# A change to a kernel

A Trainium2 kernel in raw Bass. Each change is traced through the code before it is run; then its result is given, and at the end why.

## The inputs

From the reference program:

~~~python
kernel_name = 'mk_vit_tower_cls_d1_tok_img256_3e24b0'
~~~

The reference program's inputs, by name, type and shape:

~~~text
x: float32 [32, 256, 64, 64]
cls_tok: float32 [1, 1, 256]
L0_tok_ln_q_w: float32 [256]
L0_tok_ln_q_b: float32 [256]
L0_tok_Wq: float32 [256, 256]
L0_tok_ln_kv_w: float32 [256]
L0_tok_ln_kv_b: float32 [256]
L0_tok_Wkv: float32 [512, 256]
L0_tok_proj_w: float32 [256, 256]
L0_tok_proj_b: float32 [256]
L0_attn_W_ih: float32 [256, 256]
L0_attn_W_hh: float32 [256, 256]
L0_attn_b_ih: float32 [256]
L0_attn_b_hh: float32 [256]
L0_ffn_router_w: float32 [8, 256]
L0_ffn_w1: float32 [8, 256, 256]
L0_ffn_b1: float32 [8, 256]
L0_ffn_w2: float32 [8, 256, 256]
L0_ffn_b2: float32 [8, 256]
~~~

## The kernel

This version passes the check below. Parts that the changes do not touch are left out, as marked.

~~~python
from contextlib import ExitStack
import concourse.bass as bass
from concourse import mybir
P = 128
F32 = mybir.dt.float32
F16 = mybir.dt.float16
ALU = mybir.AluOpType
ACT = mybir.ActivationFunctionType
X = mybir.AxisListType.X
B, C, IMG, STRIDE = 32, 256, 64, 4
HEADS, E = 8, 8
NPIX = STRIDE * STRIDE
D = C // HEADS
CC = C // P
TOKS = (IMG // STRIDE) ** 2
UNITS = B * TOKS // P
HALVES = TOKS // P
GP = P // NPIX
G = P // GP
PIX = P * NPIX
XBUF = 4
PT = 64
WSC = 64.0
# ... lines 24 to 30 left out
        self.two = k % 2
    def count(self, per, plus):
        return self.j * (self.width * per) + (self.k * per + plus)
class Unit(Turn):
    width = XBUF
    def __init__(self, j, k):
        super().__init__(j, k)
        self.x = k % XBUF
    def before(self, n=1):
        return Unit(self.j, self.k - n)
class Chunk(Turn):
    width = 2
    def __init__(self, j, k, last=False):
        super().__init__(j, k)
        self.last = last
# ... lines 46 to 51 left out
def wait(eng, sem, unit, per, plus):
    v = unit.count(per, plus)
    if isinstance(v, int) and v <= 0:
        return
    eng.wait_ge(sem, v)
def wait_all(eng, waits):
    values = [(sem, unit.count(per, plus)) for sem, unit, per, plus in waits]
    for _, v in values:
        eng.compute_val(v)
    for sem, v in values:
        if not isinstance(v, int) or v > 0:
# ... lines 63 to 79 stand in the diff
    ctx = ExitStack()
    with ctx:
        def sb(name, shape, dt=F32):
# ... lines 83 to 85 left out
        ident = sb("ident", [P, P])
# ... lines 87 to 101 left out
        pj_s = sb("pj_s", [P, CC, C])
        ih_s = sb("ih_s", [P, CC, C])
        hh_s = sb("hh_s", [P, CC, C])
        qb_row = sb("qb_row", [P, C])
        cvec = sb("cvec", [P, C])
        wk_st = sb("wk_st", [P, HEADS, C], F16)
        eps_c = sb("eps_c", [P, 1])
        held = sb("held", [P, 1])
        half_neg = sb("half_neg", [P, G])
# ... lines 111 to 113 left out
        def sa(name, shape, dt=F32):
            return stage_a.enter_context(nc.sbuf_tensor(name, shape, dt))
# ... lines 116 to 120 left out
        rc = [sa(f"rc{i}", [P, C]) for i in range(XBUF)]
# ... lines 122 to 126 left out
        qsT = sa("qsT", [P, HEADS, P], F16)
        u_s = [sa(f"u{i}", [P, CC, HEADS, P]) for i in range(2)]
# ... lines 129 to 132 left out
        sc2 = sa("sc2", [P, G, HEADS])
# ... lines 134 to 138 left out
        pr = sa("pr", [P, GP, NPIX])
        pc = sa("pc", [P, G, HEADS])
# ... lines 141 to 143 left out
        pdl = sa("pdl", [P, G, HEADS, GP], F16)
# ... lines 145 to 149 left out
        v_e = sa("v_e", [P, G])
        rs_px = [sa(f"rs_px{i}", [P, G]) for i in range(2)]
        qst = sa("qst", [P, 6])
        qmv = sa("qmv", [P, 2])
        qve = sa("qve", [P, 1])
# ... lines 155 to 161 stand in the diff
        h_rs = sa("h_rs", [P, 1])
        xn = sa("xn", [P, C])
        xnT = sa("xnT", [P, CC, P + 1])
        hT = [sa(f"hT{i}", [P, CC, P + 1]) for i in range(2)]
# ... lines 166 to 172 stand in the diff
            z_low pc_split tx_free
            rT_ps q_ps qs_ps u_ps xT_ps s_ps c_ps pt_ps z_ps a_ps at_ps pj_ps nt_ps h_ps ht_ps
            rT_done xT_done u_done z_done ag_done agT_done ex_done xnT_done hT_done
            q_stat q_var q_done q_split qsT_done st_done px_var s_masked s_summed sc_done c_max c_sub
            p_sum p_rec p_done pc_done h_done h_stat h_var xn_done h2_done h2_out""".split()
        s = {n: sem(n) for n in names}
        x_in = [s["x0_in"], s["x1_in"], s["x2_in"], s["x3_in"]]
        stage_wk = x_s[1][:, :, :].rearrange("p c (h n) -> p (c h) n", n=C)[:, 0:HEADS, :]
        stage_wk32 = x_s[1][:, :, :].rearrange("p c (h n) -> p (c h) n", n=C)[:, HEADS:2 * HEADS, :]
# ... lines 182 to 213 left out
        def load_x(sp, u, ahead):
# ... lines 215 to 217 left out
            if not (isinstance(t.j, int) and t.j * XBUF + t.k < 0):
                wait_all(sp, [(s["xT_ps"], t, 8, 8), (s["s_ps"], t, 2, 2), (s["r_done"], t, 1, 1)])
            k = (u.k + ahead) % XBUF
            sp.dma_start(x_s[k][:, :, :], xg[n]).then_inc(x_in[k], 16)
        def wait_x(eng, u):
            eng.wait_ge(x_in[u.x], u.j * 16 + (u.k // XBUF + 1) * 16)
        @block.sync
        def _(sp):
            sp.dma_start(x_s[0][:, :, :], xg[0]).then_inc(x_in[0], 16)
            sync_prep(sp)
            sp.dma_start(x_s[3][:, :, :], xg[3]).then_inc(x_in[3], 16)
            sp.wait_ge(s["w_ready_dve"], 1)
# ... lines 230 to 245 stand in the diff
        @block.gpsimd
        def _(pool):
            pool.memset(avg[:, :], 1.0 / C).then_inc(s["avg_set"], 1)
            pool.memset(half_neg[:, :], -0.5).then_inc(s["avg_set"], 1)
            pool.memset(eps_c[:, :], EPS).then_inc(s["avg_set"], 1)
            for i in range(2):
                pool.memset(hT[i][:, :, :], 0.0).then_inc(s["avg_set"], 1)
            pool.memset(xnT[:, :, :], 0.0).then_inc(s["avg_set"], 1)
            pool.wait_ge(s["avg_set"], 6)
            pool.wait_ge(s["cls_dve"], 3)
            pool.tensor_tensor(crs, cve, half_neg[0:B, 0:1], ALU.pow).then_inc(s["cls_pool"], 1)
            STEPS = CC * P // PT
            def pooling(pool, u, c, q, q0):
                xv = x_s[u.x][:, c, :].rearrange("p (t n) -> p t n", n=NPIX)[:, q * PT:(q + 1) * PT, :]
                base = 3 * q0
                pool.tensor_tensor(add8[:, :, :], xv[:, :, 0:8], xv[:, :, 8:16], ALU.add).then_inc(s["pool_adds"], 1)
                wait(pool, s["pool_adds"], u, 3 * STEPS, base + 1)
                pool.tensor_tensor(add4[:, :, :], add8[:, :, 0:4], add8[:, :, 4:8], ALU.add).then_inc(s["pool_adds"], 1)
                wait(pool, s["pool_adds"], u, 3 * STEPS, base + 2)
                pool.tensor_tensor(add2[:, :, :], add4[:, :, 0:2], add4[:, :, 2:4], ALU.add).then_inc(s["pool_adds"], 1)
                wait(pool, s["pool_adds"], u, 3 * STEPS, base + 3)
                i = pool.tensor_tensor(r_s[u.two][:, c, q * PT:(q + 1) * PT], add2[:, :, 0], add2[:, :, 1], ALU.add)
                if q0 == STEPS - 1:
                    i.then_inc(s["r_done"], 1)
            def pool_part(pool, u, parts):
                for n in parts:
                    if n == 0:
                        wait_x(pool, u)
# ... lines 274 to 283 stand in the diff
                    wait(pool, s["qve_done"], u, 1, 1)
                    pool.tensor_tensor(q_rs[:, :], qve[:, :], half_neg[:, 0:1], ALU.pow).then_inc(s["q_rs_done"], 1)
                if back:
                    wait(pool, s["pc_split"], w, 2, 2)
                    for part, dst in ((pch, pdh), (pcl, pdl)):
                        pool.tensor_tensor(dst[:, :, :, :].rearrange("p g h t -> p (g h) t"),
# ... lines 290 to 316 stand in the diff
        def _(act):
            act.wait_ge(s["consts_in"], 16 * NCONST)
            act.wait_ge(s["avg_set"], 6)
            act.activation(rnn_b[:, 0:1], bih_c[:, 0:1], ACT.Identity, bias=bhh_c[:, 0:1]).then_inc(s["prep_act"], 1)
            act.activation(rnn_b[:, 1:2], bih_c[:, 1:2], ACT.Identity, bias=bhh_c[:, 1:2]).then_inc(s["prep_act"], 1)
            act.wait_ge(s["prep_pe"], 3)
            act.activation(vb_col, MI[0][:, 0:CC], ACT.Copy).then_inc(s["prep_act"], 1)
            act.wait_ge(s["cls_pe"], 1)
            act.activation(xnT[:, :, P:P + 1], MI[1][:, 0:CC * B].rearrange("p (c b) -> p c b", b=B)[:, :, 0:1],
                           ACT.Copy).then_inc(s["w_ready_act"], 1)
            def x_out(act, u, fills):
                for f in fills:
                    wait(act, s["xT_ps"], u, 8, f + 1)
                    act.activation(xTh[u.x][:, 2 * f:2 * f + 2, :],
                                   TX[f % 2][:, :].rearrange("p (g c) -> p g c", c=C), ACT.Copy).then_inc(s["xT_done"], 1)
            def z_out(act, w, fills):
                for f in fills:
                    wait(act, s["z_ps"], w, 4, f + 1)
# ... lines 335 to 385 stand in the diff
            over_slots(act, slot)
        @block.tensor
        def _(pe):
            mm = pe.matmul
# ... lines 390 to 392 left out
            for i, w in ((0, sq), (1, sv)):
                for c in range(CC):
                    last = mm(US[i][:, 0:C], avg[:, :], w[:, c, :], start=(c == 0), stop=(c == CC - 1))
# ... lines 396 to 415 left out
            def x_turn(pe, u, fills):
                for f in fills:
                    wait(pe, s["tx_free"], u, 8, f - 1)
                    for i in range(2):
                        g = 2 * f + i
                        for c in range(CC):
                            last = pe.transpose(TX[f % 2][:, i * C + c * P:i * C + (c + 1) * P],
                                                x_s[u.x][:, c, g * P:(g + 1) * P], ident[:, :])
                    last.then_inc(s["xT_ps"], 1)
            def weigh(pe, w, fills):
                for f in fills:
                    c, half = f // 2, f % 2
# ... lines 428 to 436 stand in the diff
                        g = half * 8 + i
                        o = bank[:, :, i * GP:(i + 1) * GP]
                        hi, lo = xTh[w.x][:, g, c * P:(c + 1) * P], xTl[w.x][:, g, c * P:(c + 1) * P]
                        mm(o, hi, pdh[:, g, :, :], start=True, stop=False)
                        mm(o, hi, pdl[:, g, :, :], start=False, stop=False)
                        last = mm(o, lo, pdh[:, g, :, :], start=False, stop=True)
                    last.then_inc(s["z_ps"], 1)
            def score(pe, v, quarter):
                f = quarter // 2
                if quarter == 0:
                    wait(pe, s["u_done"], v, 4, 4)
                if quarter % 2 == 0:
                    wait(pe, s["s_masked"], v, 2, f)
                for i in range(4 * (quarter % 2), 4 * (quarter % 2) + 4):
                    g = f * 8 + i
                    for c in range(CC):
                        last = mm(US[0][:, i * 64:(i + 1) * 64], x_s[v.x][:, c, g * P:(g + 1) * P],
# ... lines 454 to 500 stand in the diff
                    q16 = MI[1][:, :].bitcast(F16)
                    for h in range(HEADS):
# ... lines 503 to 516 stand in the diff
                        for c in range(CC):
                            wh, wl = wvh[:, c, h * D:(h + 1) * D], wvl[:, c, h * D:(h + 1) * D]
                            mm(o, zh[:, c, h, :], wh, start=(c == 0), stop=False)
# ... lines 520 to 578 stand in the diff
            n = [0]
            def chain(ins):
# ... lines 581 to 584 left out
            for c in range(CC):
                chain(dve.tensor_scalar(sq[:, c, :], raw_q[:, c, :], lq_w[:, c:c + 1], 1.0 / NPIX, ALU.mult, ALU.mult))
                chain(dve.tensor_scalar(sv[:, c, :], raw_v[:, c, :], lkv_w[:, c:c + 1], None, ALU.mult))
            for c in range(CC):
                chain(dve.tensor_scalar(bq_rep[:, c, :], ident[:, :], 0.0, lq_b[:, c:c + 1], ALU.mult, ALU.add))
            chain(dve.tensor_copy(ident16[:, :], ident[:, :]))
            dve.bn_stats(cst, cls_row[:, :]).then_inc(s["cls_dve"], 1)
# ... lines 592 to 594 left out
            dve.tensor_scalar(cve, cmv[:, 1:2], EPS, None, ALU.add).then_inc(s["cls_dve"], 1)
            dve.wait_ge(s["cls_pool"], 1)
            dve.tensor_scalar(cxn, cls_row[:, :], cmv[:, 0:1], crs, ALU.subtract, ALU.mult).then_inc(s["cls_dve"], 1)
# ... lines 598 to 616 left out
            dve.tensor_tensor(cvec[:, :], ZB[1][:, 0:C], projb_row[:, :], ALU.add).then_inc(s["w_ready_dve"], 1)
            def x_low(dve, u, fills):
                for f in fills:
                    wait(dve, s["xT_done"], u, 8, f + 1)
                    dve.tensor_tensor(xTl[u.x][:, 2 * f:2 * f + 2, :].rearrange("p g c -> p (g c)"), TX[f % 2][:, :],
                                      xTh[u.x][:, 2 * f:2 * f + 2, :].rearrange("p g c -> p (g c)"), ALU.subtract)
                    for i in range(2):
                        ins = dve.bn_stats(st[:, 2 * f + i, :], TX[f % 2][:, i * C:(i + 1) * C])
                    ins.then_inc(s["tx_free"], 1)
            def z_out_low(dve, w, fills):
                for f in fills:
                    wait(dve, s["z_done"], w, 4, f + 1)
                    c, half = f // 2, f % 2
                    dve.scalar_tensor_tensor(zl[:, c, :, half * 64:half * 64 + 64], ZB[f % 2][:, :].rearrange("p (h n) -> p h n", n=64),
                                             1.0 / WSC, zh[:, c, :, half * 64:half * 64 + 64], ALU.mult,
                                             ALU.subtract).then_inc(s["z_low"], 1)
            def unmask(dve, v, f):
                wait(dve, s["s_ps"], v, 2, f + 1)
                dve.tensor_tensor(sm[:, :, :], US[0][:, :].rearrange("p (a t) -> p a t", t=GP),
                                  mask[:, :].unsqueeze(1).to_broadcast([P, G // 2 * HEADS, GP]), ALU.mult).then_inc(s["s_masked"], 1)
# ... lines 637 to 644 stand in the diff
                    wait(dve, s["p_sum"], w, 1, 1)
                    dve.reciprocal(rden[:, :], den[:, :]).then_inc(s["p_rec"], 1)
                    wait(dve, s["p_rec"], w, 1, 1)
# ... lines 648 to 662 stand in the diff
                    wait(dve, s["pd_done"], w, 2, 0)
# ... lines 664 to 671 stand in the diff
                                             ALU.add).then_inc(s["q_done"], 1)
                    wait(dve, s["q_done"], u, 1, 1)
                    qv = q_s[:, :].rearrange("p (h d) -> p h d", d=D)
                    dve.tensor_copy(qs[:, :, 0, :], qv).then_inc(s["q_split"], 1)
                    wait(dve, s["q_split"], u, 3, 1)
# ... lines 677 to 717 stand in the diff
                    dve.tensor_reduce(mx[:, :], cv, X, ALU.max).then_inc(s["c_max"], 1)
# ... lines 719 to 731 stand in the diff
                    wait(dve, s["px_ve_done"], u, 2, 2)
                    dve.scalar_tensor_tensor(v_d[:, :], v_b[:, :], C / 4.0, v_b[:, :], ALU.mult, ALU.mult).then_inc(s["px_var"], 1)
                    wait(dve, s["px_var"], u, 3, 1)
                    dve.tensor_tensor(v_a[:, :], v_d[:, :], v_c[:, :], ALU.add).then_inc(s["px_var"], 1)
                    wait(dve, s["px_var"], u, 3, 2)
                    wait(dve, s["rs_px_done"], u, 1, 0)
                    dve.tensor_scalar(v_e[:, :], v_a[:, :], 1.0 / C, EPS, ALU.mult, ALU.add).then_inc(s["px_var"], 1)
            over_slots(dve, slot)
# ... lines 740 to 788 left out
        def _(sp):
# ... lines 790 to 802 left out
            def chunk(sp, ch):
                if ch.last:
                    wait(sp, s["y_done"], ch, YF, E + 1)
                    sp.dma_start(out[:, 0, :], acc[ch.two][0:B, 0, :]).then_inc(out_done[0], 16)
# ... lines 807 to 816 left out
                for i, img in enumerate(imgs):
                    sp.dma_start(out[img, 1:TOKS + 1, :].rearrange("(t p) c -> p t c", p=P),
                                 acc[ch.two][:, i * HALVES:(i + 1) * HALVES, :]).then_inc(out_done[ch.two], 16)
# ... lines 820 to 830 left out
        def wait_h(eng, ch):
            if ch.last:
                eng.wait_ge(s["cls_h"], 1)
            else:
                eng.wait_ge(hc_in[ch.two], ch.j * 16 + (ch.k // 2 + 1) * 16)
        @block2.gpsimd
        def _(pool):
            def prep(pool, ch):
                n, t = ch.rows, ch.tiles
                wait(pool, s["e_ve"], ch, 1, 1)
                pool.tensor_tensor(ers[0:n, 0:t], eve[0:n, 0:t], half_neg[0:n, 0:t], ALU.pow).then_inc(s["e_rs"], 1)
                wait(pool, s["tok_done"], ch, TPC, t)
                stored = (ch.j + ch.k // 2) * (16 * TPC // HALVES)
                if not isinstance(stored, int) or stored > 0:
                    pool.wait_ge(out_done[ch.two], stored)
                pool.tensor_tensor(acc[ch.two][0:n, 0:t, :], hc[ch.two][0:n, 0:t, :], tok[ch.two][0:n, 0:t, :],
                                   ALU.add).then_inc(s["base_done"], 1)
            prep(pool, Chunk(0, 0))
            def chunk(pool, ch):
                if not ch.last:
                    nxt = ch.next()
# ... lines 852 to 854 left out
        def _(act):
            def turned(act, ch):
                for c in range(CC):
                    wait(act, s["tt_ps"], ch, CC, c + 1)
                    act.activation(th[ch.two][:, c, 0:ch.cols], TT[c][:, 0:ch.cols], ACT.Copy).then_inc(s["th_done"], 1)
            def route_exp(act, ch):
                n, t = ch.rows, ch.tiles
                wait(act, s["route"], ch, ROUTE, 2)
                act.activation(small["le"][0:n, 0:t, :], small["ls"][0:n, 0:t, :], ACT.Exp,
                               scale=1.0 / WSC).then_inc(s["le_done"], 1)
            def gates_turned(act, ch):
                wait(act, s["ct_ps"], ch, 1, 1)
                act.activation(cT[:, 0:ch.cols], TT[0][0:E, 0:ch.cols], ACT.Copy).then_inc(s["cT_done"], 1)
            def gelus(act, ch, e):
                for m in range(CC):
                    wait(act, s["l1_ps"], ch, 2 * E, 2 * e + m + 1)
                    for dst, done in ((g32, "g32_done"), (gh, "gh_done")):
                        act.activation(dst[e % 2][:, m, 0:ch.cols], L1[m][:, 0:ch.cols], ACT.Gelu,
                                       bias=b1_s[:, e, m:m + 1], scale=1.0 / WSC).then_inc(s[done], 1)
# ... lines 874 to 889 left out
        def _(pe):
            mm = pe.matmul
# ... lines 892 to 983 left out
        def _(dve):
            def stats(dve, ch):
                n = ch.rows
                wait_h(dve, ch)
                for i in range(ch.tiles):
                    dve.bn_stats(est[0:n, i, :], hc[ch.two][0:n, i, :]).then_inc(s["e_stat"], 1)
# ... lines 990 to 994 left out
                dve.tensor_scalar(eve[0:n, 0:ch.tiles], emv[0:n, 0:ch.tiles, 1], EPS, None, ALU.add).then_inc(s["e_ve"], 1)
            def normal(dve, ch):
                n = ch.rows
                wait(dve, s["e_rs"], ch, 1, 1)
                for i in range(ch.tiles):
                    dve.tensor_scalar(tok[ch.two][0:n, i, :], hc[ch.two][0:n, i, :], emv[0:n, i, 0:1], ers[0:n, i:i + 1],
                                      ALU.subtract, ALU.mult).then_inc(s["tok_done"], 1)
            def low(dve, ch):
                for c in range(CC):
                    wait(dve, s["th_done"], ch, CC, c + 1)
                    dve.tensor_tensor(tl[ch.two][:, c, 0:ch.cols], TT[c][:, 0:ch.cols], th[ch.two][:, c, 0:ch.cols],
                                      ALU.subtract).then_inc(s["tl_done"], 1)
# ... lines 1007 to 1047 left out
            def gelu_low(dve, ch, e):
                for m in range(CC):
                    wait(dve, s["g32_done"], ch, 2 * E, 2 * e + m + 1)
                    wait(dve, s["gh_done"], ch, 2 * E, 2 * e + m + 1)
                    dve.tensor_tensor(gl[e % 2][:, m, 0:ch.cols], g32[e % 2][:, m, 0:ch.cols], gh[e % 2][:, m, 0:ch.cols],
                                      ALU.subtract).then_inc(s["gl_done"], 1)
# ... lines 1054 to 1077 left out
            dve.tensor_scalar(rt32[:, :, :], rt32[:, :, :], WSC, None, ALU.mult).then_inc(s["rt_scaled"], 1)
# ... lines 1079 to 1081 left out
            dve.tensor_tensor(rtl[:, :, :], rt32[:, :, :], rth[:, :, :], ALU.subtract).then_inc(s["rt_lo"], 1)
# ... lines 1083 to 1153 left out
~~~

## The check

Each version is built for the chip and then run in the instruction-level simulator with its race detector on. The run must end, and the outputs must be finite and agree with the reference within bounds. A version can fail by a data race, a semaphore race, a deadlock, NaN or inf, wrong values, a read of memory that it has not written, or a refusal by the build. The simulator fills memory that was never written with NaN and refuses most reads of bytes that still belong to an earlier tile.

## Change 1, to the kernel above

~~~diff
--- before.py
+++ after.py
@@ -63,17 +63,16 @@
             eng.wait_ge(sem, v)
 def over_slots(eng, slot, spare=0):
     last = UNITS // XBUF - 1
+    for k in range(XBUF):
+        slot(eng, Unit(0, k), True, k >= 1, k >= 2, k >= 3)
+    with eng.Fori(0, last - spare) as j:
+        for k in range(XBUF, 2 * XBUF):
+            slot(eng, Unit(j, k), True, True, True, True)
+    for n in range(spare):
+        for k in range(XBUF, 2 * XBUF):
+            slot(eng, Unit(last - spare + n, k), True, True, True, True)
     for k in range(3):
-        slot(eng, Unit(0, k), True, k >= 1, k >= 2)
-    with eng.Fori(0, last - spare) as j:
-        for k in range(3, XBUF + 3):
-            slot(eng, Unit(j, k), True, True, True)
-    for n in range(spare):
-        for k in range(3, XBUF + 3):
-            slot(eng, Unit(last - spare + n, k), True, True, True)
-    slot(eng, Unit(last, 3), True, True, True)
-    slot(eng, Unit(last, 4), False, True, True)
-    slot(eng, Unit(last, 5), False, False, True)
+        slot(eng, Unit(last, XBUF + k), False, k < 1, k < 2, True)
 def vit_tower(nc, xg, cls_tok, ln_q_w, ln_q_b, wqT, ln_kv_w, ln_kv_w_col, ln_kv_b, wk, wvT, projT, proj_b,
               wihT, whhT, b_ih, b_hh, routerT, w1, b1, w2, b2, ident_in, mask_in, iota_in, out):
     h2_dram = nc.dram_tensor("h2_dram", [UNITS, P, C], F32, kind="Internal").ap()
@@ -155,7 +154,7 @@
         q_rs = sa("q_rs", [P, 1])
         ag = sa("ag", [P, C])
         agT = sa("agT", [P, CC, P])
-        h_s = [sa(f"h{i}", [P, C]) for i in range(2)]
+        h_s = sa("h_s", [P, C])
         hst = sa("hst", [P, 6])
         hmv = sa("hmv", [P, 2])
         hve = sa("hve", [P, 1])
@@ -166,7 +165,6 @@
         h2 = sa("h2", [P, C])
         pbank = [ctx.enter_context(nc.psum_tensor(f"bank{i}", [P, 512], F32)) for i in range(8)]
         TX, US, ZB, MI = pbank[0:2], pbank[2:4], pbank[4:6], pbank[6:8]
-        UB = [US[1], ZB[0], ZB[1], US[1]]
         names = """consts_in wk_in cls_in prep_in x0_in x1_in x2_in x3_in
             avg_set prep_pe prep_act prep_dve prep_pool cls_pe cls_dve cls_act cls_pool w_ready_dve w_ready_act
             pool_adds r_done qve_done q_rs_done rc_done px_ve_done rs_px_done h_rs_done pd_done clsH_done hve_done
@@ -230,16 +228,16 @@
             sp.wait_ge(s["w_ready_act"], 1)
             for n in (1, 2):
                 sp.dma_start(x_s[n][:, :, :], xg[n]).then_inc(x_in[n], 16)
-            def slot(sp, u, front, mid, back):
-                v, w = u.before(), u.before(2)
+            def slot(sp, u, front, mid, back, end):
+                v, z = u.before(), u.before(3)
                 if mid:
                     t = v.j * XBUF + v.k
                     if not isinstance(t, int) or t + XBUF < UNITS:
                         load_x(sp, v, XBUF)
-                if back:
-                    n = w.j * XBUF + w.k
+                if end:
+                    n = z.j * XBUF + z.k
                     n = n if isinstance(n, int) else sp.snap(n, min_val=0, max_val=UNITS - 1)
-                    wait_all(sp, [(s["h2_done"], w, 1, 1)])
+                    wait_all(sp, [(s["h2_done"], z, 1, 1)])
                     sp.dma_start(h2_dram[n], h2[:, :]).then_inc(s["h2_out"], 16)
             over_slots(sp, slot, 1)
             sp.wait_ge(s["h2_out"], 16 * UNITS)
@@ -274,10 +272,13 @@
                         wait(pool, s["q_ps"], u, 1, -1)
                     pooling(pool, u, n // (P // PT), n % (P // PT), n)
             pool_part(pool, Unit(0, 0), range(STEPS))
-            def slot(pool, u, front, mid, back):
-                v, w = u.before(), u.before(2)
+            def slot(pool, u, front, mid, back, end):
+                v, w, z = u.before(), u.before(2), u.before(3)
                 nxt = Unit(u.j, u.k + 1)
                 more = front and not (isinstance(u.j, int) and u.j * XBUF + u.k + 1 >= UNITS)
+                if mid:
+                    wait(pool, s["px_var"], v, 3, 3)
+                    pool.tensor_tensor(rs_px[v.two][:, :], v_e[:, :], half_neg[:, :], ALU.pow).then_inc(s["rs_px_done"], 1)
                 if front:
                     wait(pool, s["q_var"], u, 1, 1)
                     pool.tensor_tensor(qve[:, :], qmv[:, 1:2], eps_c[:, :], ALU.add).then_inc(s["qve_done"], 1)
@@ -290,27 +291,22 @@
                                            part[:, :, :].rearrange("p g h -> p (g h)").unsqueeze(2).to_broadcast([P, G * HEADS, GP]),
                                            mask16[:, :].unsqueeze(1).to_broadcast([P, G * HEADS, GP]),
                                            ALU.mult).then_inc(s["pd_done"], 1)
-                if mid:
-                    wait(pool, s["px_var"], v, 3, 3)
-                    pool.tensor_tensor(rs_px[v.two][:, :], v_e[:, :], half_neg[:, :], ALU.pow).then_inc(s["rs_px_done"], 1)
                 if front:
                     wait(pool, s["rT_done"], u, 1, 1)
                     if isinstance(u.j, int) and u.j * XBUF + u.k == 0:
                         pool.wait_ge(s["w_ready_dve"], 1)
-                    wait(pool, s["h_done"], u, 1, -2)
+                    wait(pool, s["h_done"], u, 1, -3)
                     pool.tensor_tensor(rc[u.x][:, :], rT[:, :], cvec[:, :], ALU.add).then_inc(s["rc_done"], 1)
-                if more:
-                    pool_part(pool, nxt, range(0, STEPS // 2))
-                if back:
-                    wait(pool, s["h_var"], w, 1, 1)
+                if end:
+                    wait(pool, s["h_var"], z, 1, 1)
                     pool.tensor_tensor(hve[:, :], hmv[:, 1:2], eps_c[:, :], ALU.add).then_inc(s["hve_done"], 1)
-                    wait(pool, s["hve_done"], w, 1, 1)
+                    wait(pool, s["hve_done"], z, 1, 1)
                     pool.tensor_tensor(h_rs[:, :], hve[:, :], half_neg[:, 0:1], ALU.pow).then_inc(s["h_rs_done"], 1)
                 if more:
-                    pool_part(pool, nxt, range(STEPS // 2, STEPS))
-                if back and w.two == 0:
-                    wait(pool, s["hT_done"], w, 2, 2)
-                    b = w.j * HALVES + w.k // HALVES
+                    pool_part(pool, nxt, range(STEPS))
+                if end and z.two == 0:
+                    wait(pool, s["hT_done"], z, 2, 2)
+                    b = z.j * HALVES + z.k // HALVES
                     pool.tensor_copy(clsH[:, :, bass.ds(b, 1)], hT[0][:, :, P:P + 1]).then_inc(s["clsH_done"], 1)
             over_slots(pool, slot)
         @block.scalar
@@ -335,51 +331,65 @@
                     c, half = f // 2, f % 2
                     act.activation(zh[:, c, :, half * 64:half * 64 + 64], ZB[f % 2][:, :].rearrange("p (h n) -> p h n", n=64),
                                    ACT.Copy, scale=1.0 / WSC).then_inc(s["z_done"], 1)
-            def slot(act, u, front, mid, back):
-                v, w = u.before(), u.before(2)
+            def u_out(act, u, f):
+                wait(act, s["u_ps"], u, 4, f + 1)
+                if f == 0:
+                    wait(act, s["s_ps"], u, 2, -2)
+                c, hh = f // 2, f % 2
+                act.activation(u_s[u.two][:, c, hh * 4:hh * 4 + 4, :].rearrange("p h t -> p (h t)"),
+                               US[1][:, :], ACT.Copy, scale=C ** -0.5 / WSC).then_inc(s["u_done"], 1)
+            def slot(act, u, front, mid, back, end):
+                v, w, z = u.before(), u.before(2), u.before(3)
+                if end:
+                    wait(act, s["a_ps"], z, 1, 1)
+                    act.activation(ag[:, :], MI[0][:, 0:C], ACT.Copy, scale=1.0 / WSC).then_inc(s["ag_done"], 1)
                 if front:
                     wait(act, s["rT_ps"], u, 1, 1)
                     wait(act, s["rc_done"], u, 1, 0)
                     act.activation(rT[:, :], MI[1][:, 0:C], ACT.Copy, scale=1.0 / NPIX).then_inc(s["rT_done"], 1)
-                    x_out(act, u, [0, 1, 2])
-                if back:
-                    z_out(act, w, [0, 1])
-                if front:
+                    x_out(act, u, [0])
+                if end:
+                    wait(act, s["at_ps"], z, 1, 1)
+                    act.activation(agT[:, :, :].rearrange("p c t -> p (c t)"), ZB[0][:, 0:C], ACT.Copy).then_inc(s["agT_done"], 1)
+                if front:
+                    x_out(act, u, [1, 2])
                     wait(act, s["qs_ps"], u, 1, 1)
                     act.activation(qsT[:, :, :].rearrange("p h t -> p (h t)"), MI[1][:, :].bitcast(F16),
                                    ACT.Copy).then_inc(s["qsT_done"], 1)
-                    x_out(act, u, [3])
-                if back:
-                    z_out(act, w, [2, 3])
-                    wait(act, s["a_ps"], w, 1, 1)
-                    act.activation(ag[:, :], MI[0][:, 0:C], ACT.Copy, scale=1.0 / WSC).then_inc(s["ag_done"], 1)
-                if front:
-                    x_out(act, u, [4])
-                    for f in range(4):
-                        wait(act, s["u_ps"], u, 4, f + 1)
-                        c, hh = f // 2, f % 2
-                        act.activation(u_s[u.two][:, c, hh * 4:hh * 4 + 4, :].rearrange("p h t -> p (h t)"),
-                                       UB[f][:, :], ACT.Copy, scale=C ** -0.5 / WSC).then_inc(s["u_done"], 1)
-                if back:
-                    wait(act, s["at_ps"], w, 1, 1)
-                    act.activation(agT[:, :, :].rearrange("p c t -> p (c t)"), MI[1][:, 0:C], ACT.Copy).then_inc(s["agT_done"], 1)
-                if front:
-                    x_out(act, u, [5, 6])
-                if back:
-                    wait(act, s["nt_ps"], w, 1, 1)
+                    x_out(act, u, [3, 4])
+                if end:
+                    wait(act, s["nt_ps"], z, 1, 1)
                     act.activation(xnT[:, :, 0:P], MI[1][:, 0:C].rearrange("p (c t) -> p c t", t=P),
                                    ACT.Copy).then_inc(s["xnT_done"], 1)
-                    wait(act, s["h_ps"], w, 1, 1)
-                    n = P + 1 if w.two == 0 else P
-                    if w.two == 0:
-                        b = w.j * HALVES + w.k // HALVES
+                if front:
+                    u_out(act, u, 0)
+                    x_out(act, u, [5])
+                if back:
+                    z_out(act, w, [0])
+                if end:
+                    wait(act, s["h_ps"], z, 1, 1)
+                    n = P + 1 if z.two == 0 else P
+                    if z.two == 0:
+                        b = z.j * HALVES + z.k // HALVES
                         if not (isinstance(b, int) and b == 0):
                             act.wait_ge(s["clsH_done"], b)
                     for m in range(CC):
-                        act.activation(hT[w.two][:, m, 0:n], MI[0][:, m * 256:m * 256 + n], ACT.Tanh,
+                        act.activation(hT[z.two][:, m, 0:n], MI[0][:, m * 256:m * 256 + n], ACT.Tanh,
                                        bias=rnn_b[:, m:m + 1]).then_inc(s["hT_done"], 1)
+                if back:
+                    z_out(act, w, [1])
+                if front:
+                    u_out(act, u, 1)
+                    x_out(act, u, [6])
+                if back:
+                    z_out(act, w, [2])
+                if front:
+                    u_out(act, u, 2)
+                if back:
+                    z_out(act, w, [3])
                 if front:
                     x_out(act, u, [7])
+                    u_out(act, u, 3)
                 if mid:
                     wait(act, s["c_sub"], v, 1, 1)
                     act.activation(ex[:, :, :], lg[:, :, :], ACT.Exp).then_inc(s["ex_done"], 1)
@@ -428,9 +438,7 @@
                     if f == 0:
                         wait(pe, s["pd_done"], w, 2, 2)
                         wait(pe, s["tx_free"], w, 8, 8)
-                    elif f == 1:
-                        wait(pe, s["h2_done"], w, 1, 0)
-                    else:
+                    elif f >= 2:
                         wait(pe, s["z_low"], w, 4, f - 1)
                     bank = ZB[f % 2][:, :].rearrange("p (h n) -> p h n", n=64)
                     for i in range(8):
@@ -454,47 +462,66 @@
                                   u_s[v.two][:, c, :, g * GP:(g + 1) * GP], start=(c == 0), stop=(c == CC - 1))
                 if quarter % 2:
                     last.then_inc(s["s_ps"], 1)
-            def project(pe, u, w, f):
+            def project(pe, u, f):
                 if f == 0:
                     wait(pe, s["qsT_done"], u, 1, 1)
-                    wait(pe, s["u_done"], u, 4, 0)
-                elif f == 3:
-                    wait(pe, s["u_done"], u, 4, 1)
-                else:
-                    wait(pe, s["z_low"], w, 4, f + 2)
+                wait(pe, s["u_done"], u, 4, f)
                 c, hh = f // 2, f % 2
                 for i in range(4):
                     h = hh * 4 + i
-                    last = mm(UB[f][:, i * P:(i + 1) * P], wk_st[:, h, c * P:(c + 1) * P], qsT[:, h, :],
+                    last = mm(US[1][:, i * P:(i + 1) * P], wk_st[:, h, c * P:(c + 1) * P], qsT[:, h, :],
                               start=True, stop=True)
                 last.then_inc(s["u_ps"], 1)
-            def slot(pe, u, front, mid, back):
-                v, w = u.before(), u.before(2)
+            def recur(pe, z):
+                n = P + 1 if z.two == 0 else P
+                for m in range(CC):
+                    o = MI[0][:, m * 256:m * 256 + n]
+                    for c in range(CC):
+                        mm(o, hh_s[:, c, m * P:(m + 1) * P], hT[z.two][:, c, 0:n], start=(c == 0), stop=False)
+                    if m == 0:
+                        wait(pe, s["xnT_done"], z, 1, 1)
+                    for c in range(CC):
+                        last = mm(o, ih_s[:, c, m * P:(m + 1) * P], xnT[:, c, 0:n], start=False, stop=(c == CC - 1))
+                last.then_inc(s["h_ps"], 1)
+            def slot(pe, u, front, mid, back, end):
+                v, w, z = u.before(), u.before(2), u.before(3)
                 if front:
                     wait_x(pe, u)
+                    x_turn(pe, u, [0])
                     wait(pe, s["r_done"], u, 1, 1)
-                    wait(pe, s["xnT_done"], w, 1, 0)
+                    wait(pe, s["h2_done"], z, 1, 0)
                     for c in range(CC):
                         last = pe.transpose(MI[1][:, c * P:(c + 1) * P], r_s[u.two][:, c, :], ident[:, :])
                     last.then_inc(s["rT_ps"], 1)
-                    x_turn(pe, u, [0])
-                if back:
-                    wait(pe, s["p_done"], w, 1, 1)
-                    pe.transpose(ZB[0][:, 0:P], pr[:, :, :].rearrange("p t n -> p (t n)"), ident[:, :]).then_inc(s["pt_ps"], 1)
+                if end:
+                    wait(pe, s["ag_done"], z, 1, 1)
+                    wait(pe, s["c_sub"], w, 1, 1)
+                    for c in range(CC):
+                        last = pe.transpose(ZB[0][:, c * P:(c + 1) * P], ag[:, c * P:(c + 1) * P], ident[:, :])
+                    last.then_inc(s["at_ps"], 1)
                 if mid:
                     score(pe, v, 0)
                 if front:
                     x_turn(pe, u, [1])
-                    wait(pe, s["hT_done"], w, 2, 0)
+                if back:
+                    wait(pe, s["p_done"], w, 1, 1)
+                    pe.transpose(ZB[1][:, 0:P], pr[:, :, :].rearrange("p t n -> p (t n)"), ident[:, :]).then_inc(s["pt_ps"], 1)
+                if mid:
+                    score(pe, v, 1)
+                if front:
+                    x_turn(pe, u, [2])
                     for c in range(CC):
                         last = mm(MI[0][:, 0:C], r_s[u.two][:, c, :], wq_s[:, c, :], start=(c == 0), stop=(c == CC - 1))
                     last.then_inc(s["q_ps"], 1)
+                if end:
+                    wait(pe, s["agT_done"], z, 1, 1)
+                    for c in range(CC):
+                        last = mm(US[1][:, 0:C], agT[:, c, :], pj_s[:, c, :], start=(c == 0), stop=(c == CC - 1))
+                    last.then_inc(s["pj_ps"], 1)
+                if front:
+                    x_turn(pe, u, [3])
                 if mid:
-                    score(pe, v, 1)
-                if front:
-                    x_turn(pe, u, [2])
-                if back:
-                    weigh(pe, w, [0, 1])
+                    score(pe, v, 2)
                 if front:
                     wait(pe, s["q_split"], u, 3, 3)
                     wait(pe, s["rT_done"], u, 1, 1)
@@ -503,14 +530,52 @@
                         last = pe.transpose(q16[:, h * P:(h + 1) * P], qs[:, h, :, :].rearrange("p a d -> p (a d)"),
                                             ident16[:, :])
                     last.then_inc(s["qs_ps"], 1)
-                    x_turn(pe, u, [3])
-                if back:
-                    weigh(pe, w, [2, 3])
+                    x_turn(pe, u, [4])
                 if mid:
-                    score(pe, v, 2)
+                    score(pe, v, 3)
+                if end:
+                    wait(pe, s["xn_done"], z, 1, 1)
+                    if front:
+                        wait(pe, s["qsT_done"], u, 1, 1)
+                    for c in range(CC):
+                        last = pe.transpose(MI[1][:, c * P:(c + 1) * P], xn[:, c * P:(c + 1) * P], ident[:, :])
+                    last.then_inc(s["nt_ps"], 1)
+                if front:
+                    project(pe, u, 0)
+                    x_turn(pe, u, [5])
+                if back:
+                    weigh(pe, w, [0])
+                if end:
+                    if front:
+                        wait(pe, s["q_done"], u, 1, 1)
+                    recur(pe, z)
+                if back:
+                    weigh(pe, w, [1])
+                if front:
+                    project(pe, u, 1)
+                    x_turn(pe, u, [6])
+                if back:
+                    weigh(pe, w, [2])
+                if front:
+                    project(pe, u, 2)
+                if back:
+                    weigh(pe, w, [3])
+                if end:
+                    wait(pe, s["hT_done"], z, 2, 2)
+                    for c in range(CC):
+                        last = pe.transpose(MI[1][:, c * P:(c + 1) * P], hT[z.two][:, c, 0:P], ident[:, :])
+                    last.then_inc(s["ht_ps"], 1)
+                if mid:
+                    wait(pe, s["sc_done"], v, 1, 1)
+                    if back:
+                        wait(pe, s["z_low"], w, 4, 3)
+                    pe.transpose(ZB[0][:, 0:P], sc2[:, :, :].rearrange("p g h -> p (g h)"), ident[:, :]).then_inc(s["c_ps"], 1)
+                if front:
+                    x_turn(pe, u, [7])
+                    project(pe, u, 3)
                 if back:
                     wait(pe, s["z_low"], w, 4, 4)
-                    if front:
+                    if not end:
                         wait(pe, s["q_done"], u, 1, 1)
                     for h in range(HEADS):
                         o = MI[0][:, h * D:(h + 1) * D]
@@ -520,59 +585,6 @@
                             mm(o, zh[:, c, h, :], wl, start=False, stop=False)
                             last = mm(o, zl[:, c, h, :], wh, start=False, stop=(c == CC - 1))
                     last.then_inc(s["a_ps"], 1)
-                if front:
-                    x_turn(pe, u, [4])
-                    for f in range(4):
-                        project(pe, u, w, f)
-                if back:
-                    wait(pe, s["ag_done"], w, 1, 1)
-                    if front:
-                        wait(pe, s["qsT_done"], u, 1, 1)
-                    for c in range(CC):
-                        last = pe.transpose(MI[1][:, c * P:(c + 1) * P], ag[:, c * P:(c + 1) * P], ident[:, :])
-                    last.then_inc(s["at_ps"], 1)
-                if front:
-                    x_turn(pe, u, [5])
-                if back:
-                    wait(pe, s["agT_done"], w, 1, 1)
-                    for c in range(CC):
-                        last = mm(MI[0][:, 0:C], agT[:, c, :], pj_s[:, c, :], start=(c == 0), stop=(c == CC - 1))
-                    last.then_inc(s["pj_ps"], 1)
-                if mid:
-                    score(pe, v, 3)
-                if front:
-                    x_turn(pe, u, [6])
-                if back:
-                    wait(pe, s["xn_done"], w, 1, 1)
-                    for c in range(CC):
-                        last = pe.transpose(MI[1][:, c * P:(c + 1) * P], xn[:, c * P:(c + 1) * P], ident[:, :])
-                    last.then_inc(s["nt_ps"], 1)
-                    n = P + 1 if w.two == 0 else P
-                    for m in range(CC):
-                        o = MI[0][:, m * 256:m * 256 + n]
-                        for c in range(CC):
-                            mm(o, hh_s[:, c, m * P:(m + 1) * P], hT[w.two][:, c, 0:n], start=(c == 0), stop=False)
-                        if m == 0:
-                            wait(pe, s["xnT_done"], w, 1, 1)
-                        for c in range(CC):
-                            last = mm(o, ih_s[:, c, m * P:(m + 1) * P], xnT[:, c, 0:n], start=False, stop=(c == CC - 1))
-                    last.then_inc(s["h_ps"], 1)
-                if mid:
-                    wait(pe, s["sc_done"], v, 1, 1)
-                    if front:
-                        wait(pe, s["u_done"], u, 4, 2)
-                    elif back:
-                        wait(pe, s["z_low"], w, 4, 4)
-                    pe.transpose(ZB[0][:, 0:P], sc2[:, :, :].rearrange("p g h -> p (g h)"), ident[:, :]).then_inc(s["c_ps"], 1)
-                if front:
-                    x_turn(pe, u, [7])
-                if back:
-                    wait(pe, s["hT_done"], w, 2, 2)
-                    if front:
-                        wait(pe, s["u_done"], u, 4, 3)
-                    for c in range(CC):
-                        last = pe.transpose(ZB[1][:, c * P:(c + 1) * P], hT[w.two][:, c, 0:P], ident[:, :])
-                    last.then_inc(s["ht_ps"], 1)
             over_slots(pe, slot)
         @block.vector
         def _(dve):
@@ -637,8 +649,8 @@
                 wait(dve, s["s_masked"], v, 2, f + 1)
                 dve.tensor_reduce(sc[:, f * 8:f * 8 + 8, :].rearrange("p g h -> p (g h)"), sm[:, :, :], X,
                                   ALU.add).then_inc(s["s_summed"], 1)
-            def slot(dve, u, front, mid, back):
-                v, w = u.before(), u.before(2)
+            def slot(dve, u, front, mid, back, end):
+                v, w, z = u.before(), u.before(2), u.before(3)
                 if back:
                     wait(dve, s["ex_done"], w, 1, 1)
                     dve.tensor_reduce(den[:, :], ex[:, :, :], X, ALU.add).then_inc(s["p_sum"], 1)
@@ -648,15 +660,17 @@
                     dve.tensor_tensor(pr[:, :, :], ex[:, :, :], rden[:, :].unsqueeze(2).to_broadcast([P, GP, NPIX]),
                                       ALU.mult).then_inc(s["p_done"], 1)
                 if front:
+                    x_low(dve, u, [0])
                     wait(dve, s["rT_done"], u, 1, 1)
                     dve.bn_stats(qst[:, :], rT[:, :]).then_inc(s["q_stat"], 1)
                     wait(dve, s["qve_done"], u, 1, 0)
                     wait(dve, s["q_stat"], u, 1, 1)
                     dve.memset(held[:, :], 0.0)
                     dve.bn_aggr(qmv[:, :], qst[:, :]).then_inc(s["q_var"], 1)
+                    x_low(dve, u, [1])
                 if back:
                     wait(dve, s["pt_ps"], w, 1, 1)
-                    dve.scalar_tensor_tensor(pc[:, :, :], ZB[0][:, 0:P].rearrange("p (g h) -> p g h", h=HEADS), WSC,
+                    dve.scalar_tensor_tensor(pc[:, :, :], ZB[1][:, 0:P].rearrange("p (g h) -> p g h", h=HEADS), WSC,
                                              rs_px[w.two][:, :].unsqueeze(2).to_broadcast([P, G, HEADS]), ALU.mult,
                                              ALU.mult).then_inc(s["pc_done"], 1)
                     wait(dve, s["pc_done"], w, 1, 1)
@@ -664,8 +678,10 @@
                     dve.tensor_copy(pch[:, :, :], pc[:, :, :]).then_inc(s["pc_split"], 1)
                     wait(dve, s["pc_split"], w, 2, 1)
                     dve.tensor_tensor(pcl[:, :, :], pc[:, :, :], pch[:, :, :], ALU.subtract).then_inc(s["pc_split"], 1)
-                if front:
-                    x_low(dve, u, [0, 1])
+                if mid:
+                    unmask(dve, v, 0)
+                if front:
+                    x_low(dve, u, [2])
                     wait(dve, s["q_ps"], u, 1, 1)
                     wait(dve, s["q_rs_done"], u, 1, 1)
                     dve.scalar_tensor_tensor(q_s[:, :], MI[0][:, 0:C], q_rs[:, 0:1], qb_row[:, :], ALU.mult,
@@ -677,41 +693,37 @@
                     dve.tensor_tensor(qs[:, :, 1, :], qv, qs[:, :, 0, :], ALU.subtract).then_inc(s["q_split"], 1)
                     wait(dve, s["q_split"], u, 3, 2)
                     dve.tensor_copy(qs[:, :, 2:4, :], qs[:, :, 0:2, :]).then_inc(s["q_split"], 1)
-                if mid:
-                    unmask(dve, v, 0)
-                if front:
-                    x_low(dve, u, [2])
-                if back:
-                    z_out_low(dve, w, [0, 1])
-                if front:
-                    x_low(dve, u, [3])
-                if back:
-                    z_out_low(dve, w, [2, 3])
-                if front:
-                    x_low(dve, u, [4, 5])
-                if back:
-                    wait(dve, s["pj_ps"], w, 1, 1)
-                    wait(dve, s["rc_done"], w, 1, 1)
-                    dve.tensor_tensor(h_s[w.two][:, :], MI[0][:, 0:C], rc[w.x][:, :], ALU.add).then_inc(s["h_done"], 1)
-                    wait(dve, s["h_done"], w, 1, 1)
-                    dve.bn_stats(hst[:, :], h_s[w.two][:, :]).then_inc(s["h_stat"], 1)
-                    wait(dve, s["hve_done"], w, 1, 0)
-                    wait(dve, s["h_stat"], w, 1, 1)
+                if end:
+                    wait(dve, s["pj_ps"], z, 1, 1)
+                    wait(dve, s["rc_done"], z, 1, 1)
+                    dve.tensor_tensor(h_s[:, :], US[1][:, 0:C], rc[z.x][:, :], ALU.add).then_inc(s["h_done"], 1)
+                    wait(dve, s["h_done"], z, 1, 1)
+                    dve.bn_stats(hst[:, :], h_s[:, :]).then_inc(s["h_stat"], 1)
+                    wait(dve, s["hve_done"], z, 1, 0)
+                    wait(dve, s["h_stat"], z, 1, 1)
                     dve.memset(held[:, :], 0.0)
                     dve.bn_aggr(hmv[:, :], hst[:, :]).then_inc(s["h_var"], 1)
+                if front:
+                    x_low(dve, u, [3])
+                    x_low(dve, u, [4])
+                if end:
+                    wait(dve, s["h_rs_done"], z, 1, 1)
+                    dve.tensor_scalar(xn[:, :], h_s[:, :], hmv[:, 0:1], h_rs[:, 0:1], ALU.subtract,
+                                      ALU.mult).then_inc(s["xn_done"], 1)
                 if mid:
                     unmask(dve, v, 1)
-                if back:
-                    wait(dve, s["h_rs_done"], w, 1, 1)
-                    dve.tensor_scalar(xn[:, :], h_s[w.two][:, :], hmv[:, 0:1], h_rs[:, 0:1], ALU.subtract,
-                                      ALU.mult).then_inc(s["xn_done"], 1)
-                if mid:
                     wait(dve, s["s_summed"], v, 2, 2)
                     wait(dve, s["rs_px_done"], v, 1, 1)
                     dve.tensor_tensor(sc2[:, :, :], sc[:, :, :], rs_px[v.two][:, :].unsqueeze(2).to_broadcast([P, G, HEADS]),
                                       ALU.mult).then_inc(s["sc_done"], 1)
                 if front:
+                    x_low(dve, u, [5])
+                if back:
+                    z_out_low(dve, w, [0, 1])
+                if front:
                     x_low(dve, u, [6])
+                if back:
+                    z_out_low(dve, w, [2, 3])
                 if mid:
                     wait(dve, s["c_ps"], v, 1, 1)
                     cv = ZB[0][:, 0:P].rearrange("p (t n) -> p t n", n=NPIX)
@@ -719,13 +731,12 @@
                     wait(dve, s["c_max"], v, 1, 1)
                     dve.tensor_tensor(lg[:, :, :], cv, mx[:, :].unsqueeze(2).to_broadcast([P, GP, NPIX]),
                                       ALU.subtract).then_inc(s["c_sub"], 1)
+                if end:
+                    wait(dve, s["ht_ps"], z, 1, 1)
+                    wait(dve, s["h2_out"], z, 16, 0)
+                    dve.tensor_tensor(h2[:, :], MI[1][:, 0:C], h_s[:, :], ALU.add).then_inc(s["h2_done"], 1)
                 if front:
                     x_low(dve, u, [7])
-                if back:
-                    wait(dve, s["ht_ps"], w, 1, 1)
-                    wait(dve, s["h2_out"], w, 16, 0)
-                    dve.tensor_tensor(h2[:, :], ZB[1][:, 0:C], h_s[w.two][:, :], ALU.add).then_inc(s["h2_done"], 1)
-                if front:
                     wait(dve, s["tx_free"], u, 8, 8)
                     dve.tensor_tensor(v_b[:, :], st[:, :, 1], st[:, :, 4], ALU.subtract).then_inc(s["px_ve_done"], 1)
                     dve.tensor_tensor(v_c[:, :], st[:, :, 2], st[:, :, 5], ALU.add).then_inc(s["px_ve_done"], 1)
~~~

### Trace

1. Hunks in order.
 - `over_slots`: four stages (front, mid, back, end); the loop covers k 4..7 instead of 3..6; the tail is three slots with `front` False.
 - `h_s`: two buffers become one. `UB` is removed.
 - sync: the h2 store moves to z = u-3.
 - pool: `rs_px` moves up, the `rc` wait goes from -2 to -3, the h part uses z, `pool_part` is merged.
 - act: `u_out` reads US[1] only; the ag, agT, xnT and hT parts use z; agT reads ZB[0].
 - pe: `weigh`, `project`, `recur`, and a reordered slot over MI, US[1] and ZB.
 - vector: pc reads ZB[1], h_s reads US[1], h2 reads MI[1], new order.

2. Slot numbering. UNITS = 32*256/128 = 64 and `last` = 15. With spare 0, the prologue is units 0..3, `Fori(0, 15)` with k 4..7 gives 4j+k = 4..63, and the tail `Unit(15, 4..6)` is 64, 65, 66 with mid 63, back 62..63, end 61..63. The old code, `Fori(0,15)` with k 3..6 followed by `Unit(last, 3)` = 63, confirms an exclusive end. Every stage sees each unit once.

3. Is rc safe with one more slot of life? It has four buffers. Unit u overwrites that of u-4, and `wait(pool, s["h_done"], u, 1, -3)` demands u-3 increments, meaning units 0..u-4 are done. For u = 4 that is 1. It closes.

4. Can the single h_s be overwritten before h2 reads it? The next write waits `pj_ps`. The PE passed `wait(pe, s["h2_done"], z, 1, 0)` earlier in that slot, which covers the preceding z. The wait chain closes it.

5. PSUM MI[1]. rT follows `h2_done` of the previous z; q16 follows `rT_done`; xn follows `qsT_done`; hT follows `hT_done`, which follows `h_ps` and so the xnT read. Closed. MI[0]: q precedes `recur`, which waits `q_done`; a follows the `hT_done` wait, or in slot 2 `if not end` waits `q_done`; the next q follows the `ag_done` wait. Closed.

6. PSUM US[1]. pj comes after `score(pe, v, 0)` has waited for four `u_done` of v. `project` 0 comes after `xn_done`, hence after the h_s read. Each later `project` waits `u_done` f. Closed. ZB[1]: pt follows the previous slot's `z_low` 4, and `weigh` 1 follows `pd_done`, which depends on the pc read. ZB[0]: `weigh` 0 follows `agT_done`; c follows `z_low` 3 (fills 0 and 2 read). Closed.

7. Does the steady slot wait in a circle? `x_turn` 7 needs `tx_free` of fill 5. Vector reaches fill 5 after `sc_done`, which needs scores 0..3, issued by the PE earlier. z_low 1 needs z_done 2, which needs `weigh` 1, issued before `weigh` 2's wait for z_low 1. `ht_ps` is issued before `x_turn` 7 and the h2 read stands before `x_low` 7. No cycle appears for a middle unit such as 20.

8. rs_px moved earlier: `rs_px[v.two]` was last read for unit v-2 by pc in the previous slot, and pool passed `pc_split` there. Closed.

9. Last loop trip on pool. The guard is `more = front and not (isinstance(u.j, int) and u.j * XBUF + u.k + 1 >= UNITS)`. The pool call is `over_slots(pool, slot)`, spare 0. Before, unit 63 was `Unit(last, 3)` with an integer j, so the guard fired. Now unit 63 is j = 14, k = 7 inside `Fori`, where j is the loop's value, not an int; the body is emitted once, so `more` is True there. Then `nxt = Unit(j, 8)`, which is unit 64, and `pool_part(pool, nxt, range(STEPS))` runs.

10. Can that be harmless? At n = 0 it calls `wait_x(pool, u)`: x = 0, value 14*16 + (8//4 + 1)*16 = 224 + 48 = 272. x_in[0] is raised by 16 for each load of units 0, 4, ..., 60, which is 16 loads and 256.

11. Does sync load a unit 64? Sync uses spare 1, so units 60..63 have integer j = 14. There v = 59..62, and `t + XBUF < UNITS` permits only v = 59, loading unit 63. Tail v = 63 gives 67, refused. So 256 is the final value, and pool waits for 272 for ever.

12. What follows: pool never reaches the tail slot for unit 63's `rs_px_done`, nor `pd_done` for unit 62, nor `h_rs_done` for 61. Vector waits at `rs_px_done` and the PE at `pd_done` or `xn_done`. The first block cannot end.

13. Another tail check, on the PE: in `if end` stands `wait(pe, s["c_sub"], w, 1, 1)` with no condition on `back`. In the tail slot 66, w = Unit(15, 4), count 60 + 4 + 1 = 65. `c_sub` is incremented once per mid unit, 0..63, which is 64. This wait cannot be met either, even apart from step 10. Slot 65 asks for 64 and passes.

14. Earlier failures: the bank and buffer orders of steps 3 to 8 hold up to unit 63. SBUF shrinks by one [P, C] buffer. Negative z counts in slots 0..2 are skipped by the `v <= 0` return.

15. Weighing: the two unmet waits (272 against 256, and 65 against 64) are certain on every schedule. No race was found ahead of them in the printed lines. The forecast is a hang near the end of the first block, met first on pool after unit 63.

Verdict before the run: it deadlocks (chance of passing: 3 in 100).

### Result

The version deadlocked.

~~~text
DeadlockException: Deadlock detected!
simulate(): machine quiescent with 24 timeline(s) still parked — deadlock:
  core 0 I-1308: parked on SemWait { wait: SyncWait { sync_type: semaphore, id: 145, ant_name: Some("nt_ps"), wait_mode: sem_ge_imm, wait_value: Some(62), wait_reg: None }, receive_overhead_ns: 8 }
  core 0 I-211: parked on SemWait { wait: SyncWait { sync_type: semaphore, id: 177, ant_name: Some("h2_done"), wait_mode: sem_ge_imm, wait_value: Some(62), wait_reg: None }, receive_overhead_ns: 0 }
  core 0 I-3499: parked on SemWait { wait: SyncWait { sync_type: semaphore, id: 176, ant_name: Some("xn_done"), wait_mode: sem_ge_imm, wait_value: Some(62), wait_reg: None }, receive_overhead_ns: 29 }
[cut]
~~~

## Trying a fix

Steps 9 to 12: `pool` waits for `x_in[0]` 272 against 256 before slot 64, so `h_rs_done` for unit 61 never comes and `xn_done`, `nt_ps` and `h2_done` stay short of 62. Step 13 holds too: slot 66 asks `c_sub` for 65. Pool needs integer last units; `c_sub` needs `back`.

~~~diff
--- before.py
+++ after.py
@@ -309,5 +309,5 @@
                     b = z.j * HALVES + z.k // HALVES
                     pool.tensor_copy(clsH[:, :, bass.ds(b, 1)], hT[0][:, :, P:P + 1]).then_inc(s["clsH_done"], 1)
-            over_slots(pool, slot)
+            over_slots(pool, slot, 1)
         @block.scalar
         def _(act):
@@ -496,5 +496,6 @@
                 if end:
                     wait(pe, s["ag_done"], z, 1, 1)
-                    wait(pe, s["c_sub"], w, 1, 1)
+                    if back:
+                        wait(pe, s["c_sub"], w, 1, 1)
                     for c in range(CC):
                         last = pe.transpose(ZB[0][:, c * P:(c + 1) * P], ag[:, c * P:(c + 1) * P], ident[:, :])
~~~

With `spare` 1 pool runs units 60 to 63 with j = 14 as an integer, so `more` is False at 63 and no unit 64 is pooled. Slot 65 already waits for the last `c_sub`, 64, so slot 66 may skip it. The risk is in the tail, which has not run to its end: without `front`, `MI[1]` is freed through `xn_done`, which Vector raises after the previous h2 read. `ZB[0]` follows `z_low` 4. Both orders look closed. Chance of passing: 88 in 100.

The patched version failed with a data race.

~~~text
RaceCondition: Single-core race (core 0)
WRITE(h_s) without proper synchronization with prior op READ(h_s) which is DVE instruction #3799, but this WRITE is only synchronized with DVE instructions through #3798.
Prior Instruction I-5094 : DVE TensorTensor wait:S[h2_out]>=992 out=[dt.float32@h2_set:[[256, 128], [1, 256]]] in=[dt.float32@bank7_set:[[512, 128], [1, 256]], dt.float32@h_s_set:[[256, 128], [1, 256]]] op=AluOpType.add  update:S[h2_done]++1
Current Instruction I-5097 : DVE TensorTensor wait:S[rc_done]>=64 out=[dt.float32@h_s_set:[[256, 128], [1, 256]]] in=[dt.float32@bank3_set:[[512, 128], [1, 256]], dt.float32@rc3_set:[[256, 128], [1, 256]]] op=AluOpType.add  update:S[h_done]++1
~~~

### A second try, on top of the first

The hang is gone; a race that it hid in the tail shows. 992 = 62 * 16, so the prior read of `h_s` is the h2 sum of unit 62 in slot 65. The write asks `rc_done` 64: unit 63, slot 66. Change 1 folded two `h_s` buffers into one. Step 4 rests on `wait(pe, s["h2_done"], z, 1, 0)`, which stands under `if front:` and is absent in slots 64 to 66. Slot 65 still passes Vector's own later waits, such as `p_sum`, before its write; slot 66 has neither `back` nor `mid`, so its `pj_ps` and `rc_done` waits cover nothing past #3798. With one buffer, a repair must order the write after the preceding h2 read. A wait on Vector before the write does so in every slot, and `xn_done` carries it to the PE's next `MI[1]` write.

~~~diff
--- before.py
+++ after.py
@@ -696,4 +696,5 @@
                     dve.tensor_copy(qs[:, :, 2:4, :], qs[:, :, 0:2, :]).then_inc(s["q_split"], 1)
                 if end:
+                    wait(dve, s["h2_done"], z, 1, 0)
                     wait(dve, s["pj_ps"], z, 1, 1)
                     wait(dve, s["rc_done"], z, 1, 1)
~~~

For unit 63 the new wait asks `h2_done` 63, raised by the very read in the message, so the write follows it. For unit 0 the count is 0 and no wait is made. Vector issues the awaited sum one slot earlier, and its next increment follows the wait, so neither a circle nor a semaphore race arises. Slot 66's remaining writes to `ag`, `agT`, `xnT`, `hT`, `hve` and `h_rs` look ordered by their waits; an unseen pair there is the remaining risk. Chance of passing: 88 in 100.

The patched version passed the check.

The pass confirms that the three mended places suffice together; none ran alone, and the patched version was not run on a chip. The patch cures both faults and keeps the four stages and the single `h_s`. The `h2_done` wait stands in every slot with `end`, though only slot 66 was reported. A second `h2_done` wait on the PE, under `if end:` before the `US[1]` product, would be another place to mend; the one under `if front:` has to stay, because it also orders the rT transposes into `MI[1]` after the h2 read.

## Why change 1 failed

The rule for the hang, from the code: a wait must not exceed the total of its increments. Before the change, `Unit(last, 3)` gave the last unit an integer j, so the guard in `more` could fire, and no wait of the tail asked for a unit past the last. A chip would hang too, by that same count; not run.

The rule for the race: with one buffer, each write of `h_s` has to be ordered after the preceding unit's h2 read by a wait or an explicit drain that also stands in the drain slots. The message shows that the race detector asks this of two instructions on one engine. Before the change `h_s[w.two]` alternated between two buffers, so neighbouring units never shared one.

The trace in hindsight. Steps 9 to 11 decided it, and 272 against 256 recounts correctly. Step 13's second wait is real, was not reached in the first run, and is skipped in the patched version.

False: step 4, "The PE passed `wait(pe, s["h2_done"], z, 1, 0)` earlier in that slot": that wait stands under `if front:`, so slots 64 to 66 skip it. The race at unit 63 came of this.
False: step 14, "the bank and buffer orders of steps 3 to 8 hold up to unit 63": the order of `h_s` fails at unit 63's write.
False: step 7, "z_low 1 needs z_done 2, which needs `weigh` 1": fill 0 waits f + 1 = 1, so it needs z_done 1 and `weigh` 0.
False: step 12, "Vector waits at `rs_px_done`": the `h_rs_done` wait comes first in slot 64. Of its "`pd_done` or `xn_done`" the message settles `xn_done`.

To carry over. When slots move between peeled code and a runtime loop, check every `isinstance(u.j, int)` guard at the last unit. Compare each wait in the drain slots with the total number of increments of its semaphore. When two buffers become one, check that the wait which protects the single buffer also stands in the drain slots.
